# A change to a kernel

A Trainium2 kernel in raw Bass. Each change is traced through the code before it is run; then its result is given, and at the end why.

## The inputs

From the reference program:

~~~python
kernel_name = 'mk_conv_seq_d1_conv_nchw256_r4_8e952e'
~~~

The reference program's inputs, by name, type and shape:

~~~text
x: float32 [32, 64, 16, 16]
L0_conv_dw0_w: float32 [64, 1, 3, 3]
L0_conv_dw0_s: float32 [64]
L0_conv_dw0_b: float32 [64]
L0_conv_f0_w1: float32 [128, 64, 1, 1]
L0_conv_f0_s1: float32 [128]
L0_conv_f0_b1: float32 [128]
L0_conv_f0_w2: float32 [64, 128, 1, 1]
L0_conv_f0_s2: float32 [64]
L0_conv_f0_b2: float32 [64]
L0_conv_wq: float32 [64, 64]
L0_conv_wkv: float32 [128, 64]
L0_conv_pos: float32 [1, 49, 64]
L0_conv_scale_p: float32 [1, 1, 64]
L0_conv_dwc_w: float32 [16, 1, 5, 5]
L0_conv_dwc_b: float32 [16]
L0_conv_proj_w: float32 [64, 64]
L0_conv_proj_b: float32 [64]
L0_conv_dw1_w: float32 [64, 1, 3, 3]
L0_conv_dw1_s: float32 [64]
L0_conv_dw1_b: float32 [64]
L0_conv_f1_w1: float32 [128, 64, 1, 1]
L0_conv_f1_s1: float32 [128]
L0_conv_f1_b1: float32 [128]
L0_conv_f1_w2: float32 [64, 128, 1, 1]
L0_conv_f1_s2: float32 [64]
L0_conv_f1_b2: float32 [64]
~~~

## The kernel

This version passes the check below. Parts that the changes do not touch are left out, as marked.

~~~python
from contextlib import ExitStack
import numpy as np
import concourse.bass as bass
from concourse import mybir
F32 = mybir.dt.float32
BF16 = mybir.dt.bfloat16
ALU = mybir.AluOpType
ACT = mybir.ActivationFunctionType
AX_X = mybir.AxisListType.X
B, C, HW, HID = 32, 64, 16, 128
NH, HD, WR = 4, 16, 7
PX = HW * HW
NG = 8
GP = 2
GC = GP * PX
TOK = WR * HW
NT = 5
TC = 2 * C
PITCH = HW + 1
PROWS = 2 * HW + 1
PADDED = 3 + (PROWS + 2) * PITCH
EPS = 1e-6
CONSTS = [("ident", 128), ("mask_band", 128), ("mask_bot", 128), ("head_mask", NH),
          ("win_band", 3), ("win_bot", 6), ("pos_sel", 256), ("pad_sum", 96), ("pad_of", 256), ("s1", WR * 35)]
WEIGHTS = [("dw0w", 9), ("dw0s", 1), ("dw0b", 1), ("dw1w", 9), ("dw1s", 1), ("dw1b", 1),
# ... lines 26 to 28 left out
def columns(table):
    at, out = 0, {}
    for name, n in table:
        out[name] = (at, at + n)
        at += n
    return out, at
CCOL, CTOT = columns(CONSTS)
WCOL, WTOT = columns(WEIGHTS)
def shape_constants():
    c = np.zeros((128, CTOT), np.float32)
    def put(name):
        a, b = CCOL[name]
        return c[:, a:b]
# ... lines 42 to 74 left out
    s2 = np.zeros((35, HW, TOK), np.float32)
# ... lines 76 to 82 left out
class Count:
    def __init__(self, sem):
        self.sem, self.n = sem, 0
    def mark(self, ins):
        ins.then_inc(self.sem, 1)
        self.n += 1
        return self.n
def window_block_kernel(nc, x, weights, consts, s2_in, out):
    PE_TAPS = [[0, 2], [0, 2, 6]]
    TAPS = [[t for t in range(9) if t not in PE_TAPS[s]] for s in range(2)]
    x_v = x.rearrange("(g j a) c h w -> g (a c) j (h w)", j=GP, a=2)
    out_v = out.rearrange("(g j a) c h w -> g (a c) j (h w)", j=GP, a=2)
    with ExitStack() as ctx:
        def sb(name, *shape, dt=F32):
            return ctx.enter_context(nc.sbuf_tensor(name, list(shape), dt))
        def sem(name):
            return ctx.enter_context(nc.semaphore(name))
        ps = ctx.enter_context(nc.psum_tensor("ps", [128, 8 * 512], F32))
        def bank(k, n=1):
            return ps[:, 512 * k:512 * (k + n)]
        P_DW, P_H, P_QK, P_V = 0, 1, 3, 6
        cst = sb("cst", 128, CTOT)
        wts = sb("wts", 128, WTOT)
        def cc(name, p=128):
            a, b = CCOL[name]
            return cst[0:p, a:b]
        def ww(name, p=128):
            a, b = WCOL[name]
            return wts[0:p, a:b]
# ... lines 112 to 125 left out
        projt = sb("projt", 128, 2, C)
        projc = sb("projc", 128, 1)
# ... lines 128 to 133 left out
        pose = sb("pose", 128, NT, C)
        kpad = sb("kpad", 49, 6, C)
        kpn = sb("kpn", 49, 4)
        padr = sb("padr", 96, C)
        padrhs = sb("padrhs", 96, 8, C, dt=BF16)
        pad_of = sb("pad_of", 96, 2, 128, dt=BF16)
# ... lines 140 to 146 left out
        foc = sb("foc", 128, 2, 20)
        kf = sb("kf", 128, NT, TC)
        vband = sb("vband", 128, NG, 8, C)
        vbot = sb("vbot", 128, NG, 2, C)
        vmb = sb("vmb", 128, 3, 8, C)
        vmt = sb("vmt", 128, 6, 2, C)
        kv = sb("kv", 128, 18, C)
        prod = sb("prod", 128, NT, TC)
        den = sb("den", 128, 5, 40)
        q2 = sb("q2", 128, NT, TC)
        qt = sb("qt", 128, GP, PX)
        y = sb("y", 128, NG, GC)
        w1s = y[:, NG - 1, 0:256].rearrange("p (s n) -> p s n", s=2)
        w2s = y[0:64, NG - 1, 256:512].rearrange("p (s n) -> p s n", s=2)
        rrow = sb("rrow", 35, WR, HD)
        tband = sb("tband", TOK, HD, TOK)
        tbot = sb("tbot", 128, HD, 128)
        fmband = sb("fmband", TOK, NG * 8, C)
        fmbot = sb("fmbot", 128, NG * 2, C)
        s2 = fmband[0:35, 0:HW * TOK // C, :].rearrange("p s c -> p (s c)")
        w_in, c_in, s2_arrived = sem("w_in"), sem("c_in"), sem("s2_arrived")
        x_in = [sem(f"x_in{g}") for g in range(NG)]
        zeroed = sem("zeroed")
        xp_ready, dw_ps, x1_ready = sem("xp_ready"), sem("dw_ps"), sem("x1_ready")
        h_ps, h_ready, f_ps, res_ready = sem("h_ps"), sem("h_ready"), sem("f_ps"), sem("res_ready")
        qk_ps, v_ps, tq_ready, kraw_ready, tk_ready = sem("qk_ps"), sem("v_ps"), sem("tq_ready"), sem("kraw_ready"), sem("tk_ready")
        krelu_ready = sem("krelu_ready")
        half2_ready, half6_ready = sem("half2_ready"), sem("half6_ready")
        sq_ready, t3_ready, s6_ready = sem("sq_ready"), sem("t3_ready"), sem("s6_ready")
        ratio_ready, foc_ready, kf_ready = sem("ratio_ready"), sem("foc_ready"), sem("kf_ready")
        v_ready, vm_ready = sem("v_ready"), sem("vm_ready")
        kv_ps, kv_ready, ks_ps, prod_ready, q2_ready = sem("kv_ps"), sem("kv_ready"), sem("ks_ps"), sem("prod_ready"), sem("q2_ready")
        qt_ps, qt_ready, y_ps, y_ready = sem("qt_ps"), sem("qt_ready"), sem("y_ps"), sem("y_ready")
        fm_ps, fm_ready = sem("fm_ps"), sem("fm_ready")
        tp_ps, ysum_ready, pj_ps = sem("tp_ps"), sem("ysum_ready"), sem("pj_ps")
        stored = sem("stored")
        exp_ready, ln_ready, pad_root, band_matrix = sem("exp_ready"), sem("ln_ready"), sem("pad_root"), sem("band_matrix")
        ffn_ps, vp_ps, spread_ps, projc_ps, inv_ps = sem("ffn_ps"), sem("vp_ps"), sem("spread_ps"), sem("projc_ps"), sem("inv_ps")
        pos_ps, pads_ps, matrix_ps = sem("pos_ps"), sem("pads_ps"), sem("matrix_ps")
        abs_ready, u_ready, scaled, diag_ready, blocks = sem("abs_ready"), sem("u_ready"), sem("scaled"), sem("diag_ready"), sem("blocks")
        inv_ready, pos_ready, spread_ready, e_ready = sem("inv_ready"), sem("pos_ready"), sem("spread_ready"), sem("e_ready")
        pad_ratio, pads_focused, set_up, bottom_matrix = sem("pad_ratio"), sem("pads_focused"), sem("set_up"), sem("bottom_matrix")
        dve_step = sem("dve_step")
        FM_SLOTS = {4: [0], 5: [1, 2], 6: [3, 4], 8: [5], 9: [6, 7], 10: [8, 9]}
        FM_BANK = [1, 1, 2, 1, 2, 1, 1, 2, 3, 4]
        MIXED = NG + 4
        SLOTS = 2 * NG
        AHEAD = 5
        def chunks_before(n):
            return sum(len(chunks) for slot, chunks in FM_SLOTS.items() if slot < n)
        def dw_bank(m):
            return bank(7 if m >= MIXED and m % 2 == 0 else P_DW)
        def turn_bank(g):
            return bank(1 if g < 4 else 3 + g % 2)
        def project_bank(g):
            return bank(2 if g < 4 else 5 + g % 2)
        block = ctx.enter_context(nc.Block())
        def padded(m):
            v = xp[:, m % 2, 1 + PITCH:1 + PITCH + GP * (HW + 1) * PITCH]
            return v.rearrange("p (j h w) -> p j h w", j=GP, w=PITCH)[:, :, 0:HW, 0:HW]
        def tap_rows(m, tap):
            dy, dx = tap // 3 - 1, tap % 3 - 1
            at = 1 + (1 + dy) * PITCH + dx
            return xp[:, m % 2, at:at + PROWS * PITCH].rearrange("p (r w) -> p r w", w=PITCH)[:, :, 0:HW]
        def shifted(m, tap):
            dy, dx = tap // 3 - 1, tap % 3 - 1
            at = 1 + (1 + dy) * PITCH + dx
            full = xp[:, m % 2, :]
            return bass.AP(full.tensor, full.offset + at, [list(full.ap[0]), [(HW + 1) * PITCH, GP], [PITCH, HW], [1, HW]])
        @block.sync
        def _(eng):
            eng.dma_start(wts[:, :], weights).then_inc(w_in, 16)
            for g in range(NG):
                eng.dma_start(xin[:, g, :].rearrange("p (j n) -> p j n", j=GP), x_v[g]).then_inc(x_in[g], 16)
            for g in range(NG):
                eng.wait_ge(res_ready, NG + g + 1)
                eng.dma_start(out_v[g], xin[:, g, :].rearrange("p (j n) -> p j n", j=GP)).then_inc(stored, 16)
            eng.wait_ge(stored, 16 * NG)
        @block.gpsimd
        def _(eng):
            eng.memset(xp[:, :, :], 0.0).then_inc(zeroed, 1)
            eng.memset(w1t[:, :, :, :], 0.0).then_inc(zeroed, 1)
            eng.memset(wqk[:, :, :], 0.0).then_inc(zeroed, 1)
            eng.memset(wv[:, :, :], 0.0).then_inc(zeroed, 1)
            eng.memset(projt[:, :, :], 0.0).then_inc(zeroed, 1)
            eng.memset(ones[:, :], 1.0).then_inc(zeroed, 1)
            eng.memset(tbot[:, :, :], 0.0).then_inc(zeroed, 1)
            eng.wait_ge(c_in, 16)
            eng.wait_ge(e_ready, 1)
            for g in range(NG):
                eng.wait_ge(krelu_ready, g + 1)
                if g >= 2:
                    eng.wait_ge(t3_ready, g - 1)
                    eng.wait_ge(sq_ready, g - 1)
                eng.tensor_tensor(tqk[:, g % 2, :, TC:2 * TC].rearrange("p t (a c) -> p t a c", a=2),
                                  kraw[:, :, :].rearrange("p t (a c) -> p t a c", a=2),
                                  etile[:, :, :].unsqueeze(1).broadcast_to([128, NT, 2, C]), ALU.add).then_inc(tk_ready, 1)
                eng.wait_ge(sq_ready, g + 1)
                eng.wait_ge(tk_ready, g + 1)
                if g >= 2:
                    eng.wait_ge(q2_ready, g - 1)
                eng.tensor_tensor(t3[:, g % 2, :, :], sq[:, :, :], tqk[:, g % 2, :, :], ALU.mult).then_inc(t3_ready, 1)
                if g >= 1:
                    eng.wait_ge(ratio_ready, g)
                halves = sq[:, :, :].rearrange("p t (s c) -> p (t s) c", c=C)
                eng.tensor_tensor(half2[:, :, :], halves[:, :, 0:C // 2], halves[:, :, C // 2:C], ALU.add).then_inc(half2_ready, 1)
                eng.wait_ge(s6_ready, g + 1)
                halves = s6[:, :, :].rearrange("p t (s c) -> p (t s) c", c=C)
                eng.tensor_tensor(halves[:, :, 0:C // 2], halves[:, :, 0:C // 2], halves[:, :, C // 2:C], ALU.add).then_inc(half6_ready, 1)
                eng.wait_ge(v_ready, 2 * (g + 1))
                if g >= 1:
                    eng.wait_ge(kv_ps, g)
                for w in range(3):
                    eng.tensor_scalar(vmb[:, w, :, :], vband[:, g, :, :], cc("win_band")[:, w:w + 1], 0.0,
                                      ALU.mult, ALU.add)
                for w in range(6):
                    last = eng.tensor_scalar(vmt[:, w, :, :], vbot[:, g, :, :], cc("win_bot")[:, w:w + 1], 0.0,
                                             ALU.mult, ALU.add)
                last.then_inc(vm_ready, 1)
        @block.scalar
        def _(eng):
            eng.dma_start(cst[:, :], consts).then_inc(c_in, 16)
            eng.dma_start(s2[:, :], s2_in).then_inc(s2_arrived, 16)
            def pad(g):
                eng.wait_ge(x_in[g], 16)
                if g == 0:
                    eng.wait_ge(zeroed, 1)
                if g >= 2:
                    eng.wait_ge(x1_ready, g - 1)
                    eng.wait_ge(dw_ps, g - 1)
                eng.activation(padded(g), xin[:, g, :].rearrange("p (j h w) -> p j h w", j=GP, h=HW),
                               ACT.Copy).then_inc(xp_ready, 1)
            def hidden(m):
                s = m // NG
                for a in range(2):
                    eng.wait_ge(h_ps, 2 * m + a + 1)
                    if m >= 2 and a == 0:
                        eng.wait_ge(f_ps, m - 1)
                    eng.activation(hid[:, m % 2, a, :], bank(P_H + a), ACT.Relu,
                                   bias=ww(f"f{s}b1")).then_inc(h_ready, 1)
            def take_v(g):
                eng.wait_ge(v_ps, g + 1)
                eng.activation(vband[:, g, :, :], ps[:, 512 * P_V:512 * P_V + 512].rearrange("p (s c) -> p s c", c=C),
                               ACT.Copy).then_inc(v_ready, 1)
                eng.activation(vbot[:, g, :, :], ps[:, 512 * P_V + 512:512 * P_V + 640].rearrange("p (s c) -> p s c", c=C),
                               ACT.Copy).then_inc(v_ready, 1)
            def relu_k(g):
                eng.wait_ge(kraw_ready, g + 1)
                eng.activation(kraw[:, :, :], kraw[:, :, :], ACT.Relu).then_inc(krelu_ready, 1)
            def squares(g):
                eng.wait_ge(tq_ready, g + 1)
                eng.wait_ge(tk_ready, g + 1)
                if g >= 1:
                    eng.wait_ge(ratio_ready, g)
                eng.activation(sq[:, :, :], tqk[:, g % 2, :, :], ACT.Square).then_inc(sq_ready, 1)
            def sixth(g):
                eng.wait_ge(t3_ready, g + 1)
                if g >= 1:
                    eng.wait_ge(ratio_ready, g)
                eng.activation(s6[:, :, :], t3[:, g % 2, :, :], ACT.Square).then_inc(s6_ready, 1)
            def ratio(g):
                eng.wait_ge(ratio_ready, g + 1)
                eng.activation(foc[:, g % 2, :], nrm[:, 3, :], ACT.Sqrt).then_inc(foc_ready, 1)
            def take_qt(g):
                eng.wait_ge(qt_ps, g + 1)
                eng.activation(qt[:, :, :], bank(P_V).rearrange("p (j n) -> p j n", j=GP), ACT.Copy).then_inc(qt_ready, 1)
            def take_kv(g):
                eng.wait_ge(kv_ps, g + 1)
                if g >= 1:
                    eng.wait_ge(y_ps, g)
                src = ps[:, 512 * P_QK:512 * P_QK + 1536].rearrange("p (k n) -> p k n", k=3)[:, :, 0:384]
                for h in range(NH):
                    last = eng.activation(kv[:, :, :].rearrange("p (k s) c -> p k (s c)", k=3)[:, :, h:384:NH],
                                          src[:, :, h:384:NH], ACT.Copy, scale=cc("head_mask")[:, h:h + 1])
                last.then_inc(kv_ready, 1)
            def take_y(g):
                eng.wait_ge(y_ps, g + 1)
                eng.activation(y[:, g, :], bank(P_V + 1), ACT.Copy).then_inc(y_ready, 1)
            def take_fm(c):
                eng.wait_ge(fm_ps, c + 1)
                half, part = divmod(c, 5)
                if part < 4:
                    src = bank(FM_BANK[c])[0:TOK].rearrange("p (d s h) -> p s d h", d=4, h=NH)
                    dst = fmband[:, 32 * half:32 * half + 32, 16 * part:16 * part + 16]
                else:
                    src = bank(FM_BANK[c]).rearrange("p (d s h) -> p s d h", d=HD, h=NH)
                    dst = fmbot[:, 8 * half:8 * half + 8, :]
                eng.activation(dst.rearrange("p s (d h) -> p s d h", h=NH), src, ACT.Copy).then_inc(fm_ready, 1)
            pad(0)
            eng.wait_ge(abs_ready, 1)
            eng.activation(sp[:, 1:2], sp[:, 0:1], ACT.Exp, scale=-1.0).then_inc(exp_ready, 1)
            eng.wait_ge(u_ready, 1)
            eng.activation(sp[:, 3:4], sp[:, 2:3], ACT.Ln).then_inc(ln_ready, 1)
            eng.wait_ge(pad_ratio, 1)
            eng.activation(kpn[:, 2:3], kpn[:, 3:4], ACT.Sqrt).then_inc(pad_root, 1)
            for n in range(SLOTS):
                g1, g2 = n - 1, n - 2
                if 0 <= g1 < NG:
                    relu_k(g1)
                    squares(g1)
                    take_v(g1)
                if n + 1 < NG:
                    pad(n + 1)
                if 0 <= g2 < NG:
                    take_kv(g2)
                if 0 <= g1 < NG:
                    sixth(g1)
                hidden(n)
                if 0 <= g2 < NG:
                    take_qt(g2)
                for c in FM_SLOTS.get(n, []):
                    take_fm(c)
                if 0 <= g1 < NG:
                    ratio(g1)
                if 0 <= g2 < NG:
                    take_y(g2)
                if n == 0:
                    eng.wait_ge(matrix_ps, 1)
                    for q in range(4):
                        src = bank(3 + q)[0:TOK, 0:448].rearrange("p (x y d) -> p d y x", x=4, y=WR)
                        dst = tband[:, :, :].rearrange("p d (y x) -> p d y x", x=HW)[:, :, :, 4 * q:4 * q + 4]
                        last = eng.activation(dst, src, ACT.Copy)
                    last.then_inc(band_matrix, 1)
        @block.tensor
        def _(eng):
            def conv(m):
                s, g = divmod(m, NG)
                eng.wait_ge(xp_ready, m + 1)
                if m == MIXED:
                    eng.wait_ge(y_ready, NG)
                elif m > MIXED:
                    eng.wait_ge(res_ready, m - 1)
                elif m >= 1:
                    eng.wait_ge(res_ready, m)
                taps = PE_TAPS[s]
                for i, tap in enumerate(taps):
                    last = eng.matmul(dw_bank(m), diag[:, 2 * s + i, :], shifted(m, tap), start=(i == 0), stop=(i == len(taps) - 1))
                last.then_inc(dw_ps, 1)
            def ffn1(m):
                s = m // NG
                eng.wait_ge(x1_ready, m + 1)
                if m >= 1:
                    eng.wait_ge(h_ready, 2 * m)
                if m > min(FM_SLOTS):
                    eng.wait_ge(fm_ready, chunks_before(m))
                if NG <= m + 1 < NG + 4:
                    eng.wait_ge(xp_ready, m + 2)
                for a in range(2):
                    eng.matmul(bank(P_H + a), w1t[:, s, a, :], x1[:, m % 2, :], start=True, stop=True).then_inc(h_ps, 1)
            def ffn2(m):
                s = m // NG
                for a in range(2):
                    eng.wait_ge(h_ready, 2 * m + a + 1)
                    last = eng.matmul(dw_bank(m)[64 * a:64 * a + 64], w2t[:, s, :], hid[:, m % 2, a, :], start=True, stop=True)
                last.then_inc(f_ps, 1)
            def by_token(g, o, w, n):
                for t in range(4):
                    at = PX * (t % 2) + TOK * (t // 2)
                    eng.matmul(ps[:, o + n * t:o + n * t + n], x2[:, g, at:at + 128], w, start=True, stop=True)
                for j in range(GP):
                    at = PX * j + PX - 64
                    last = eng.matmul(ps[64 * j:64 * j + 64, o + 4 * n:o + 5 * n], x2[:, g, at:at + 64], w,
                                      start=True, stop=True)
                return last
            def project_qk(g):
                eng.wait_ge(res_ready, g + 1)
                if g >= 2:
                    eng.wait_ge(kv_ready, g - 1)
                by_token(g, 512 * P_QK, wqk[:, :, :].rearrange("p s c -> p (s c)"), 2 * TC).then_inc(qk_ps, 1)
            def project_v(g):
                if g >= 1:
                    eng.wait_ge(prod_ready, g)
                by_token(g, 512 * P_V, wv[:, :, :].rearrange("p s c -> p (s c)"), TC).then_inc(v_ps, 1)
            def key_value(g):
                eng.wait_ge(kf_ready, g + 1)
                eng.wait_ge(vm_ready, g + 1)
                if g + 1 < NG:
                    eng.wait_ge(kraw_ready, g + 2)
                    eng.wait_ge(tq_ready, g + 2)
                for t in range(4):
                    b, j = divmod(t, 2)
                    for a in range(2):
                        o = 512 * (P_QK + j) + 192 * b
                        eng.matmul(ps[64 * a:64 * a + 64, o:o + 192], kf[:, t, 64 * a:64 * a + 64],
                                   vmb[:, :, 2 * t + a, :], start=True, stop=True)
                for a in range(2):
                    o = 512 * (P_QK + 2)
                    last = eng.matmul(ps[64 * a:64 * a + 64, o:o + 384], kf[:, 4, 64 * a:64 * a + 64],
                                      vmt[:, :, a, :], start=True, stop=True)
                last.then_inc(kv_ps, 1)
            def key_sum(g):
                eng.wait_ge(kf_ready, g + 1)
                eng.wait_ge(v_ready, 2 * (g + 1))
                if g >= 1:
                    eng.wait_ge(qt_ready, g)
                    eng.wait_ge(y_ready, g)
                o = 512 * P_V
                eng.matmul(ps[:, o:o + 512], cc("mask_band"), kf[:, 0:4, :].rearrange("p t c -> p (t c)"), start=True, stop=False)
                eng.matmul(ps[:, o:o + 512], pad_of[:, 0, :], padrhs[:, :, :].rearrange("p s c -> p (s c)"),
                           start=False, stop=True)
                eng.matmul(ps[:, o + 512:o + 640], cc("mask_bot"), kf[:, 4, :], start=True, stop=False)
                eng.matmul(ps[:, o + 512:o + 640], pad_of[:, 1, :],
                           padrhs[:, 0:2, :].rearrange("p s c -> p (s c)"), start=False, stop=True).then_inc(ks_ps, 1)
            def turn_q(g):
                eng.wait_ge(q2_ready, g + 1)
                eng.wait_ge(v_ready, 2 * min(g + 2, NG))
                v = bank(P_V).rearrange("p (j n) -> p j n", j=GP)
                eng.transpose(v[:, :, PX - 64:PX], q2[:, 4, :], ident)
                for t in range(4):
                    b, j = divmod(t, 2)
                    last = eng.transpose(v[:, j, TOK * b:TOK * b + TOK], q2[0:TOK, t, :], cc("ident", TOK)[:, 0:TOK])
                last.then_inc(qt_ps, 1)
            def attend(g):
                eng.wait_ge(kv_ready, g + 1)
                eng.wait_ge(qt_ready, g + 1)
                for j in range(GP):
                    for wy in range(3):
                        for wx in range(3):
                            slot = 8 * 0 + (6 * j + 3 * wy + wx if wy < 2 else 12 + 3 * j + wx)
                            ry, rx = slice(WR * wy, min(WR * wy + WR, HW)), slice(WR * wx, min(WR * wx + WR, HW))
                            for a in range(2):
                                p = slice(64 * a, 64 * a + 64)
                                src = qt[p, j, :].rearrange("p (h w) -> p h w", w=HW)[:, ry, rx]
                                dst = ps[p, 512 * (P_V + 1) + PX * j:512 * (P_V + 1) + PX * j + PX]
                                dst = dst.rearrange("p (h w) -> p h w", w=HW)[:, ry, rx]
                                last = eng.matmul(dst, kv[p, slot, :], src, start=True, stop=True)
                last.then_inc(y_ps, 1)
            def window_conv(c):
# ... lines 475 to 488 left out
                else:
                    for dc in range(HD):
                        last = eng.matmul(out_ps[:, 32 * dc:32 * dc + 32], tbot[:, dc, :],
                                          vbot[:, gs, :, NH * dc:NH * dc + NH].rearrange("p g s h -> p (g s) h"),
                                          start=True, stop=True)
                last.then_inc(fm_ps, 1)
            def turn_fm(g):
                eng.wait_ge(fm_ready, chunks_before(g + NG - 1))
                eng.wait_ge(h_ready, 2 * (g + NG - 1))
                if g >= 6:
                    eng.wait_ge(ysum_ready, g - 1)
                v = turn_bank(g).rearrange("p (j n) -> p j n", j=GP)
                eng.transpose(v[:, :, PX - 64:PX], fmbot[:, 2 * g:2 * g + 2, :].rearrange("p s c -> p (s c)"), ident)
                for t in range(4):
                    b, j = divmod(t, 2)
                    s = 8 * g + 2 * t
                    last = eng.transpose(v[:, j, TOK * b:TOK * b + TOK],
                                         fmband[:, s:s + 2, :].rearrange("p s c -> p (s c)"), cc("ident", TOK)[:, 0:TOK])
                last.then_inc(tp_ps, 1)
            def project(g):
                eng.wait_ge(ysum_ready, g + 1)
                if g >= 6:
                    eng.wait_ge(xp_ready, NG + g - 1)
                eng.matmul(project_bank(g), projt[:, :, :].rearrange("p a c -> p (a c)"), y[:, g, :],
                           start=True, stop=True).then_inc(pj_ps, 1)
            eng.wait_ge(c_in, 16)
            eng.wait_ge(diag_ready, 1)
            conv(0)
            eng.wait_ge(scaled, 1)
            for s in range(2):
                eng.transpose(bank(3)[:, 128 * s:128 * s + 128], w1s[:, s, :], ident)
            for s in range(2):
                last = eng.transpose(bank(3)[:, 256 + 64 * s:320 + 64 * s], w2s[:, s, :], cc("ident", 64)[:, 0:64])
            last.then_inc(ffn_ps, 1)
            eng.transpose(bank(4)[:, 0:64], ww("wv", 64), cc("ident", 64)[:, 0:64])
            eng.transpose(bank(4)[:, 64:128], ww("proj", 64), cc("ident", 64)[:, 0:64]).then_inc(vp_ps, 1)
            for y_out in range(WR):
                last = eng.matmul(bank(7)[0:35, HD * y_out:HD * y_out + HD],
                                  cc("s1", 25)[:, 35 * y_out:35 * y_out + 35], ww("dwcw", 25), start=True, stop=True)
            last.then_inc(spread_ps, 1)
            eng.wait_ge(inv_ready, 1)
            eng.wait_ge(zeroed, 6)
            eng.transpose(bank(5)[:, 0:128], wqks[:, :], ident)
            eng.matmul(bank(5)[:, 128:192], ones[:, :], dinv[:, :], start=True, stop=True).then_inc(inv_ps, 1)
            eng.wait_ge(blocks, 1)
            eng.matmul(bank(6)[:, 0:1], projt[:, :, :].rearrange("p a c -> p (a c)"), ww("dwcb"),
                       start=True, stop=True).then_inc(projc_ps, 1)
            ffn1(0)
            eng.wait_ge(pos_ready, 1)
            for k in range(2):
                last = eng.matmul(bank(5)[:, 256 + 64 * k:320 + 64 * k], cc("pos_sel", 49)[:, 128 * k:128 * k + 128],
                                  kpad[:, 0, :], start=True, stop=True)
            last.then_inc(pos_ps, 1)
            ffn2(0)
            eng.wait_ge(pads_focused, 1)
            eng.matmul(bank(7)[0:96, 384:448], cc("pad_sum", 49), kpad[:, 5, :], start=True, stop=True).then_inc(pads_ps, 1)
            eng.wait_ge(s2_arrived, 16)
            eng.wait_ge(set_up, 1)
            for x_out in range(HW):
                o = 112 * (x_out % 4)
                last = eng.matmul(bank(3 + x_out // 4)[0:TOK, o:o + 112], s2[:, TOK * x_out:TOK * x_out + TOK],
                                  rrow[:, :, :].rearrange("p y d -> p (y d)"), start=True, stop=True)
            last.then_inc(matrix_ps, 1)
            for n in range(1, SLOTS):
                g1, g2, c = n - 1, n - 2, n + 1 - NG
                if n == 1:
                    eng.wait_ge(band_matrix, 1)
                if 0 <= g1 < NG:
                    project_qk(g1)
                if 0 <= g2 < NG:
                    key_sum(g2)
                if 0 <= c < NG:
                    turn_fm(c)
                conv(n)
                if 0 <= g1 < NG:
                    project_v(g1)
                if 0 <= g2 < NG:
                    key_value(g2)
                if 0 <= c < NG:
                    project(c)
                ffn1(n)
                if 0 <= g2 < NG:
                    turn_q(g2)
                ffn2(n)
                for k in FM_SLOTS.get(n, []):
# ... lines 574 to 577 left out
        def _(eng):
            step = Count(dve_step)
            def link(ins):
                eng.wait_ge(dve_step, step.mark(ins))
            def fold(s):
                link(eng.tensor_scalar(dwf[:, s, :], ww(f"dw{s}w"), ww(f"dw{s}s"), None, ALU.mult))
                link(eng.tensor_scalar(dwf[:, s, 4:5], dwf[:, s, 4:5], 1.0, None, ALU.add))
            def diagonals(s):
                for i, tap in enumerate(PE_TAPS[s]):
                    last = eng.tensor_scalar(diag[:, 2 * s + i, :], ident, dwf[:, s, tap:tap + 1], None, ALU.mult)
                return last
            def tap(m, i):
                s = m // NG
                k = TAPS[s][i]
                a = acc[:, m % 2, :].rearrange("p (r w) -> p r w", w=HW)
                w = dwf[:, s, k:k + 1]
                if i == 0:
                    eng.wait_ge(xp_ready, m + 1)
                    step.mark(eng.tensor_scalar(a, tap_rows(m, k), w, ww(f"dw{s}b"), ALU.mult, ALU.add))
                else:
                    eng.wait_ge(dve_step, step.last)
                    step.mark(eng.scalar_tensor_tensor(a, tap_rows(m, k), w, a, ALU.mult, ALU.add))
                step.last = step.n
            def combine(m):
                eng.wait_ge(dw_ps, m + 1)
                eng.wait_ge(dve_step, step.last)
                if m >= 2:
                    eng.wait_ge(h_ps, 2 * (m - 1))
                full = acc[:, m % 2, :]
                a = bass.AP(full.tensor, full.offset, [list(full.ap[0]), [(HW + 1) * HW, GP], [1, PX]])
                eng.tensor_tensor(x1[:, m % 2, :].rearrange("p (j n) -> p j n", j=GP),
                                  dw_bank(m).rearrange("p (j n) -> p j n", j=GP), a, ALU.add).then_inc(x1_ready, 1)
            def residual(m):
                s, g = divmod(m, NG)
                eng.wait_ge(f_ps, m + 1)
                eng.wait_ge(x1_ready, m + 1)
                dst = x2[:, g, :] if s == 0 else xin[:, g, :]
                eng.scalar_tensor_tensor(dst, dw_bank(m), ww(f"f{s}b2"), x1[:, m % 2, :], ALU.add, ALU.add)\
                   .then_inc(res_ready, 1)
            def q_t(g):
                eng.wait_ge(qk_ps, g + 1)
                if g >= 2:
                    eng.wait_ge(t3_ready, g - 1)
                src = ps[:, 512 * P_QK:512 * P_QK + 1280].rearrange("p (t n) -> p t n", t=NT)
                e = etile[:, :, :].rearrange("p a c -> p (a c)").unsqueeze(1).broadcast_to([128, NT, TC])
                eng.scalar_tensor_tensor(tqk[:, g % 2, :, 0:TC], src[:, :, 0:TC], 0.0, e, ALU.max, ALU.add)\
                   .then_inc(tq_ready, 1)
            def k_raw(g):
                eng.wait_ge(qk_ps, g + 1)
                if g >= 1:
                    eng.wait_ge(tk_ready, g)
                src = ps[:, 512 * P_QK:512 * P_QK + 1280].rearrange("p (t n) -> p t n", t=NT)
                eng.tensor_tensor(kraw[:, :, :].rearrange("p t (a c) -> p t a c", a=2),
                                  src[:, :, TC:2 * TC].rearrange("p t (a c) -> p t a c", a=2),
                                  pose[:, :, :].unsqueeze(2).broadcast_to([128, NT, 2, C]), ALU.add).then_inc(kraw_ready, 1)
            def norm2(g):
                eng.wait_ge(half2_ready, g + 1)
                step.mark(eng.tensor_reduce(nrm[:, 0, :], half2[:, :, :], AX_X, ALU.add))
            def norm6(g):
                eng.wait_ge(half6_ready, g + 1)
                link(eng.tensor_reduce(nrm[:, 1, :], s6[:, :, :].rearrange("p t (s c) -> p (t s) c", c=C)[:, :, 0:C // 2], AX_X, ALU.add))
                link(eng.reciprocal(nrm[:, 2, :], nrm[:, 1, :]))
                eng.tensor_tensor(nrm[:, 3, :], nrm[:, 0, :], nrm[:, 2, :], ALU.mult).then_inc(ratio_ready, 1)
            def ratio_of(g, qk, n):
                f = foc[:, g % 2, :].rearrange("p (t s a) -> p t s a", s=2, a=2)[:, :, qk, :]
                return f.unsqueeze(3).broadcast_to([128, NT, 2, n])
            def k_focus(g):
                eng.wait_ge(foc_ready, g + 1)
                if g >= 1:
                    eng.wait_ge(kv_ps, g)
                eng.tensor_tensor(kf[:, :, :].rearrange("p t (a c) -> p t a c", a=2),
                                  t3[:, g % 2, :, TC:2 * TC].rearrange("p t (a c) -> p t a c", a=2),
                                  ratio_of(g, 1, C), ALU.mult).then_inc(kf_ready, 1)
# ... lines 651 to 658 left out
                def by_head(k):
                    return den[:, k, :].rearrange("p (t a h) -> p t a h", t=NT, a=2)
# ... lines 661 to 665 left out
            def q_final(g):
                eng.wait_ge(dve_step, step.den)
                if g >= 1:
                    eng.wait_ge(qt_ps, g)
                r = den[:, 4, :].rearrange("p (t s) -> p t s", t=NT).unsqueeze(3).broadcast_to([128, NT, 8, HD])
                eng.tensor_tensor(q2[:, :, :].rearrange("p t (s c) -> p t s c", c=HD),
                                  t3[:, g % 2, :, 0:TC].rearrange("p t (s c) -> p t s c", c=HD), r, ALU.mult)\
                   .then_inc(q2_ready, 1)
            def add_fm(g):
                eng.wait_ge(tp_ps, g + 1)
                eng.wait_ge(y_ready, g + 1)
                eng.tensor_tensor(y[:, g, :], y[:, g, :], turn_bank(g), ALU.add).then_inc(ysum_ready, 1)
            def attended(g):
                m = NG + g
                eng.wait_ge(pj_ps, g + 1)
                eng.wait_ge(dw_ps, m - 1)
                eng.wait_ge(x1_ready, m - 1)
                for j in range(GP):
                    last = eng.scalar_tensor_tensor(padded(m)[:, j], project_bank(g)[:, PX * j:PX * j + PX]
                                                    .rearrange("p (h w) -> p h w", w=HW), projc[:, 0:1],
                                                    x2[:, g, PX * j:PX * j + PX].rearrange("p (h w) -> p h w", w=HW),
                                                    ALU.add, ALU.add)
                last.then_inc(xp_ready, 1)
            eng.wait_ge(w_in, 16)
            link(eng.tensor_scalar(sp[:, 4:5], ww("scale"), -1.0, None, ALU.mult))
            eng.tensor_tensor(sp[:, 0:1], ww("scale"), sp[:, 4:5], ALU.max).then_inc(abs_ready, 1)
            fold(0)
            eng.wait_ge(c_in, 16)
            diagonals(0).then_inc(diag_ready, 1)
            for s in range(2):
                eng.tensor_scalar(w1s[:, s, :], ww(f"w1_{s}"), ww(f"f{s}s1"), None, ALU.mult)
                last = eng.tensor_scalar(w2s[:, s, :], ww(f"w2_{s}", 64), ww(f"f{s}s2", 64), None, ALU.mult)
            last.then_inc(scaled, 1)
            eng.wait_ge(exp_ready, 1)
            eng.tensor_scalar(sp[:, 2:3], sp[:, 1:2], 1.0, None, ALU.add).then_inc(u_ready, 1)
            eng.wait_ge(u_ready, 1)
            for i in range(3):
                tap(0, i)
            link(eng.tensor_scalar(sp[:, 5:6], sp[:, 2:3], 1.0, None, ALU.subtract))
            link(eng.tensor_scalar(sp[:, 6:7], sp[:, 5:6], 0.0, None, ALU.is_equal))
            link(eng.tensor_tensor(sp[:, 5:6], sp[:, 5:6], sp[:, 6:7], ALU.add))
            link(eng.reciprocal(sp[:, 5:6], sp[:, 5:6]))
            link(eng.tensor_tensor(sp[:, 5:6], sp[:, 5:6], sp[:, 1:2], ALU.mult))
            eng.wait_ge(ln_ready, 1)
            link(eng.tensor_tensor(sp[:, 6:7], sp[:, 3:4], sp[:, 6:7], ALU.add))
            link(eng.tensor_tensor(sp[:, 6:7], sp[:, 6:7], sp[:, 5:6], ALU.mult))
            link(eng.scalar_tensor_tensor(sp[:, 7:8], ww("scale"), 0.0, sp[:, 6:7], ALU.max, ALU.add))
            link(eng.reciprocal(inv[:, :], sp[:, 7:8]))
            eng.tensor_scalar(wqks[:, :], ww("wqk"), inv[:, 0:1], None, ALU.mult)
            eng.tensor_scalar(dinv[:, :], cc("ident", 64)[:, 0:64], inv[0:64, 0:1], None, ALU.mult).then_inc(inv_ready, 1)
            eng.wait_ge(zeroed, 7)
            eng.wait_ge(vp_ps, 1)
            for a in range(2):
                p = slice(64 * a, 64 * a + 64)
                for s in range(2):
                    eng.tensor_copy(w1t[p, s, a, :], bank(3)[p, 128 * s:128 * s + 128])
                eng.tensor_copy(wv[p, a, :], bank(4)[p, 0:64])
                eng.tensor_copy(projt[p, a, :], bank(4)[p, 64:128])
            eng.tensor_copy(w2t[:, :, :], bank(3)[:, 256:384].rearrange("p (s c) -> p s c", s=2)).then_inc(blocks, 1)
            for i in range(3, len(TAPS[0])):
                tap(0, i)
            combine(0)
            eng.wait_ge(inv_ps, 1)
            for a in range(2):
                p = slice(64 * a, 64 * a + 64)
                eng.tensor_copy(wqk[p, a:a + 3:2, :], bank(5)[p, 0:128].rearrange("p (s c) -> p s c", s=2))
            link(eng.tensor_copy(bc[:, :], bank(5)[:, 128:192]))
            eng.tensor_tensor(kpad[:, 0, :], ww("pos", 49), bc[0:49, :], ALU.mult).then_inc(pos_ready, 1)
            for a in range(2):
                last = eng.tensor_scalar(etile[:, a, :], bc[:, :], EPS, None, ALU.mult)
            last.then_inc(e_ready, 1)
            link(eng.tensor_scalar(kpad[:, 1, :], ww("pos", 49), 0.0, EPS, ALU.max, ALU.add))
            link(eng.tensor_tensor(kpad[:, 2, :], kpad[:, 1, :], bc[0:49, :], ALU.mult))
            link(eng.tensor_tensor(kpad[:, 3, :], kpad[:, 2, :], kpad[:, 2, :], ALU.mult))
            link(eng.tensor_reduce(kpn[:, 0:1], kpad[:, 3, :], AX_X, ALU.add))
            link(eng.tensor_tensor(kpad[:, 4, :], kpad[:, 2, :], kpad[:, 3, :], ALU.mult))
            link(eng.tensor_tensor(kpad[:, 3, :], kpad[:, 4, :], kpad[:, 4, :], ALU.mult))
            link(eng.tensor_reduce(kpn[:, 1:2], kpad[:, 3, :], AX_X, ALU.add))
            link(eng.reciprocal(kpn[:, 1:2], kpn[:, 1:2]))
            eng.tensor_tensor(kpn[:, 3:4], kpn[:, 0:1], kpn[:, 1:2], ALU.mult).then_inc(pad_ratio, 1)
            eng.wait_ge(spread_ps, 1)
            eng.tensor_copy(rrow[:, :, :], bank(7)[0:35, 0:WR * HD].rearrange("p (y d) -> p y d", d=HD))
            eng.wait_ge(projc_ps, 1)
            eng.tensor_tensor(projc[:, :], bank(6)[:, 0:1], ww("projb"), ALU.add)
            eng.tensor_copy(pad_of[:, :, :], cc("pad_of", 96).rearrange("p (k n) -> p k n", k=2))
            residual(0)
            for i in range(AHEAD):
                tap(1, i)
            eng.wait_ge(pad_root, 1)
            eng.tensor_scalar(kpad[:, 5, :], kpad[:, 4, :], kpn[:, 2:3], None, ALU.mult).then_inc(pads_focused, 1)
            eng.wait_ge(pos_ps, 1)
            for t in range(NT):
                k = t // 4
                eng.tensor_copy(pose[:, t, :], bank(5)[:, 256 + 64 * k:320 + 64 * k])
            eng.wait_ge(pads_ps, 1)
            link(eng.tensor_copy(padr[:, :], bank(7)[0:96, 384:448]))
            link(eng.tensor_copy(padrhs[:, 0, :], padr[:, :]))
            for rest in ((32, 64), (64,)):
                for at in rest:
                    p = slice(at, at + 32)
                    link(eng.tensor_tensor(padr[p, :], padr[p, :], padrhs[p, 0, :], ALU.subtract))
                    link(eng.tensor_copy(padrhs[p, 0, :], padr[p, :]))
            for s in range(1, 8):
                last = eng.tensor_copy(padrhs[:, s, :], padrhs[:, 0, :])
            last.then_inc(set_up, 1)
            fold(1)
            diagonals(1)
            for n in range(1, SLOTS):
                g1, g2, c = n - 1, n - 2, n + 1 - NG
                taps = len(TAPS[n // NG])
                ahead = list(range(AHEAD)) if n + 1 < SLOTS else []
                if n > MIXED:
                    residual(n - 1)
                if 0 <= c < NG:
                    add_fm(c)
                if 0 <= g1 < NG:
                    k_raw(g1)
                    q_t(g1)
                if n == 2:
                    eng.wait_ge(band_matrix, 1)
                    eng.tensor_copy(tbot[32:64, :, 32:64], tband[0:32, :, 0:32])
                    eng.tensor_copy(tbot[96:128, :, 96:128], tband[0:32, :, 0:32]).then_inc(bottom_matrix, 1)
                if 0 <= g2 < NG:
                    q_scale(g2)
                for i in range(AHEAD, taps):
                    tap(n, i)
                if 0 <= c < NG:
                    attended(c)
                combine(n)
                if 0 <= g2 < NG:
                    q_final(g2)
                if 0 <= g1 < NG:
                    norm2(g1)
                for i in ahead[0:2]:
                    tap(n + 1, i)
                if 0 <= g1 < NG:
                    norm6(g1)
                if n < MIXED:
                    residual(n)
                for i in ahead[2:]:
                    tap(n + 1, i)
                if 0 <= g1 < NG:
                    k_focus(g1)
            residual(SLOTS - 1)
def kernel(**inputs):
# ... lines 811 to 813 left out
    dt = f["x"].dtype
    consts, s2 = shape_constants()
    order = np.arange(C).reshape(NH, HD).T.ravel()
    w = np.zeros((128, WTOT), dt)
    def put(name, value, times=1):
        a, b = WCOL[name]
        value = value.reshape(value.shape[0], -1)
        for k in range(times):
            n = value.shape[0]
            w[n * k:n * k + n, a:a + value.shape[1]] = value
        return w[:, a:b]
    def put_twice(name, value):
        a, b = WCOL[name]
        n = value.shape[1]
        w[0:value.shape[0], a:a + n] = value
        w[0:value.shape[0], a + n:b] = value
# ... lines 830 to 849 left out
    aps = [nc.dram_tensor(n, a.shape, mybir.dt.from_np(a.dtype), kind="ExternalInput").ap() for n, a in arrays.items()]
    out = nc.dram_tensor("out", f["x"].shape, F32, kind="ExternalOutput").ap()
# ... lines 852 to 855 left out
~~~

## The check

Each version is built for the chip and then run in the instruction-level simulator with its race detector on. The run must end, and the outputs must be finite and agree with the reference within bounds. A version can fail by a data race, a semaphore race, a deadlock, NaN or inf, wrong values, a read of memory that it has not written, or a refusal by the build. The simulator fills memory that was never written with NaN and refuses most reads of bytes that still belong to an earlier tile.

## Change 1, to the kernel above

~~~diff
--- before.py
+++ after.py
@@ -183,11 +183,13 @@
         exp_ready, ln_ready, pad_root, band_matrix = sem("exp_ready"), sem("ln_ready"), sem("pad_root"), sem("band_matrix")
         ffn_ps, vp_ps, spread_ps, projc_ps, inv_ps = sem("ffn_ps"), sem("vp_ps"), sem("spread_ps"), sem("projc_ps"), sem("inv_ps")
         pos_ps, pads_ps, matrix_ps = sem("pos_ps"), sem("pads_ps"), sem("matrix_ps")
+        rows_ready, pos_read, projc_read = sem("rows_ready"), sem("pos_read"), sem("projc_read")
         abs_ready, u_ready, scaled, diag_ready, blocks = sem("abs_ready"), sem("u_ready"), sem("scaled"), sem("diag_ready"), sem("blocks")
         inv_ready, pos_ready, spread_ready, e_ready = sem("inv_ready"), sem("pos_ready"), sem("spread_ready"), sem("e_ready")
         pad_ratio, pads_focused, set_up, bottom_matrix = sem("pad_ratio"), sem("pads_focused"), sem("set_up"), sem("bottom_matrix")
         dve_step = sem("dve_step")
         FM_SLOTS = {4: [0], 5: [1, 2], 6: [3, 4], 8: [5], 9: [6, 7], 10: [8, 9]}
+        MATRIX_BANK = [6, 7, 1, 2]
         FM_BANK = [1, 1, 2, 1, 2, 1, 1, 2, 3, 4]
         MIXED = NG + 4
         SLOTS = 2 * NG
@@ -332,20 +334,30 @@
                     src = bank(FM_BANK[c]).rearrange("p (d s h) -> p s d h", d=HD, h=NH)
                     dst = fmbot[:, 8 * half:8 * half + 8, :]
                 eng.activation(dst.rearrange("p s (d h) -> p s d h", h=NH), src, ACT.Copy).then_inc(fm_ready, 1)
+            def take_matrix():
+                for q in range(4):
+                    eng.wait_ge(matrix_ps, q + 1)
+                    src = bank(MATRIX_BANK[q])[0:TOK, 0:448].rearrange("p (x y d) -> p d y x", x=4, y=WR)
+                    dst = tband[:, :, :].rearrange("p d (y x) -> p d y x", x=HW)[:, :, :, 4 * q:4 * q + 4]
+                    last = eng.activation(dst, src, ACT.Copy)
+                last.then_inc(band_matrix, 1)
             pad(0)
             eng.wait_ge(abs_ready, 1)
             eng.activation(sp[:, 1:2], sp[:, 0:1], ACT.Exp, scale=-1.0).then_inc(exp_ready, 1)
             eng.wait_ge(u_ready, 1)
             eng.activation(sp[:, 3:4], sp[:, 2:3], ACT.Ln).then_inc(ln_ready, 1)
-            eng.wait_ge(pad_ratio, 1)
-            eng.activation(kpn[:, 2:3], kpn[:, 3:4], ACT.Sqrt).then_inc(pad_root, 1)
+            eng.wait_ge(spread_ps, 1)
+            eng.activation(rrow[:, :, :], bank(4)[0:35, 128:128 + WR * HD].rearrange("p (y d) -> p y d", d=HD),
+                           ACT.Copy).then_inc(rows_ready, 1)
+            pad(1)
+            take_matrix()
             for n in range(SLOTS):
                 g1, g2 = n - 1, n - 2
                 if 0 <= g1 < NG:
                     relu_k(g1)
                     squares(g1)
                     take_v(g1)
-                if n + 1 < NG:
+                if 1 <= n and n + 1 < NG:
                     pad(n + 1)
                 if 0 <= g2 < NG:
                     take_kv(g2)
@@ -361,12 +373,13 @@
                 if 0 <= g2 < NG:
                     take_y(g2)
                 if n == 0:
-                    eng.wait_ge(matrix_ps, 1)
-                    for q in range(4):
-                        src = bank(3 + q)[0:TOK, 0:448].rearrange("p (x y d) -> p d y x", x=4, y=WR)
-                        dst = tband[:, :, :].rearrange("p d (y x) -> p d y x", x=HW)[:, :, :, 4 * q:4 * q + 4]
-                        last = eng.activation(dst, src, ACT.Copy)
-                    last.then_inc(band_matrix, 1)
+                    eng.wait_ge(pos_ps, 1)
+                    for t in range(NT):
+                        k = t // 4
+                        last = eng.activation(pose[:, t, :], bank(5)[:, 256 + 64 * k:320 + 64 * k], ACT.Copy)
+                    last.then_inc(pos_read, 1)
+                    eng.wait_ge(pad_ratio, 1)
+                    eng.activation(kpn[:, 2:3], kpn[:, 3:4], ACT.Sqrt).then_inc(pad_root, 1)
         @block.tensor
         def _(eng):
             def conv(m):
@@ -436,6 +449,8 @@
                 last.then_inc(kv_ps, 1)
             def key_sum(g):
                 eng.wait_ge(kf_ready, g + 1)
+                if g == 0:
+                    eng.wait_ge(set_up, 1)
                 eng.wait_ge(v_ready, 2 * (g + 1))
                 if g >= 1:
                     eng.wait_ge(qt_ready, g)
@@ -523,16 +538,25 @@
             eng.transpose(bank(4)[:, 0:64], ww("wv", 64), cc("ident", 64)[:, 0:64])
             eng.transpose(bank(4)[:, 64:128], ww("proj", 64), cc("ident", 64)[:, 0:64]).then_inc(vp_ps, 1)
             for y_out in range(WR):
-                last = eng.matmul(bank(7)[0:35, HD * y_out:HD * y_out + HD],
+                last = eng.matmul(bank(4)[0:35, 128 + HD * y_out:128 + HD * y_out + HD],
                                   cc("s1", 25)[:, 35 * y_out:35 * y_out + 35], ww("dwcw", 25), start=True, stop=True)
             last.then_inc(spread_ps, 1)
             eng.wait_ge(inv_ready, 1)
             eng.wait_ge(zeroed, 6)
             eng.transpose(bank(5)[:, 0:128], wqks[:, :], ident)
             eng.matmul(bank(5)[:, 128:192], ones[:, :], dinv[:, :], start=True, stop=True).then_inc(inv_ps, 1)
+            eng.wait_ge(s2_arrived, 16)
+            eng.wait_ge(rows_ready, 1)
+            for q in range(4):
+                for k in range(4):
+                    x_out = 4 * q + k
+                    last = eng.matmul(bank(MATRIX_BANK[q])[0:TOK, 112 * k:112 * k + 112], s2[:, TOK * x_out:TOK * x_out + TOK],
+                                      rrow[:, :, :].rearrange("p y d -> p (y d)"), start=True, stop=True)
+                last.then_inc(matrix_ps, 1)
             eng.wait_ge(blocks, 1)
-            eng.matmul(bank(6)[:, 0:1], projt[:, :, :].rearrange("p a c -> p (a c)"), ww("dwcb"),
+            eng.matmul(bank(5)[:, 448:449], projt[:, :, :].rearrange("p a c -> p (a c)"), ww("dwcb"),
                        start=True, stop=True).then_inc(projc_ps, 1)
+            eng.wait_ge(band_matrix, 1)
             ffn1(0)
             eng.wait_ge(pos_ready, 1)
             for k in range(2):
@@ -540,21 +564,17 @@
                                   kpad[:, 0, :], start=True, stop=True)
             last.then_inc(pos_ps, 1)
             ffn2(0)
-            eng.wait_ge(pads_focused, 1)
-            eng.matmul(bank(7)[0:96, 384:448], cc("pad_sum", 49), kpad[:, 5, :], start=True, stop=True).then_inc(pads_ps, 1)
-            eng.wait_ge(s2_arrived, 16)
-            eng.wait_ge(set_up, 1)
-            for x_out in range(HW):
-                o = 112 * (x_out % 4)
-                last = eng.matmul(bank(3 + x_out // 4)[0:TOK, o:o + 112], s2[:, TOK * x_out:TOK * x_out + TOK],
-                                  rrow[:, :, :].rearrange("p y d -> p (y d)"), start=True, stop=True)
-            last.then_inc(matrix_ps, 1)
             for n in range(1, SLOTS):
                 g1, g2, c = n - 1, n - 2, n + 1 - NG
                 if n == 1:
-                    eng.wait_ge(band_matrix, 1)
+                    eng.wait_ge(pos_read, 1)
+                    eng.wait_ge(projc_read, 1)
                 if 0 <= g1 < NG:
                     project_qk(g1)
+                if n == 1:
+                    eng.wait_ge(pads_focused, 1)
+                    eng.matmul(bank(P_V + 1)[0:96, 448:512], cc("pad_sum", 49), kpad[:, 5, :],
+                               start=True, stop=True).then_inc(pads_ps, 1)
                 if 0 <= g2 < NG:
                     key_sum(g2)
                 if 0 <= c < NG:
@@ -734,6 +754,8 @@
             for a in range(2):
                 last = eng.tensor_scalar(etile[:, a, :], bc[:, :], EPS, None, ALU.mult)
             last.then_inc(e_ready, 1)
+            for i in range(2):
+                tap(1, i)
             link(eng.tensor_scalar(kpad[:, 1, :], ww("pos", 49), 0.0, EPS, ALU.max, ALU.add))
             link(eng.tensor_tensor(kpad[:, 2, :], kpad[:, 1, :], bc[0:49, :], ALU.mult))
             link(eng.tensor_tensor(kpad[:, 3, :], kpad[:, 2, :], kpad[:, 2, :], ALU.mult))
@@ -743,33 +765,26 @@
             link(eng.tensor_reduce(kpn[:, 1:2], kpad[:, 3, :], AX_X, ALU.add))
             link(eng.reciprocal(kpn[:, 1:2], kpn[:, 1:2]))
             eng.tensor_tensor(kpn[:, 3:4], kpn[:, 0:1], kpn[:, 1:2], ALU.mult).then_inc(pad_ratio, 1)
-            eng.wait_ge(spread_ps, 1)
-            eng.tensor_copy(rrow[:, :, :], bank(7)[0:35, 0:WR * HD].rearrange("p (y d) -> p y d", d=HD))
             eng.wait_ge(projc_ps, 1)
-            eng.tensor_tensor(projc[:, :], bank(6)[:, 0:1], ww("projb"), ALU.add)
-            eng.tensor_copy(pad_of[:, :, :], cc("pad_of", 96).rearrange("p (k n) -> p k n", k=2))
+            eng.tensor_tensor(projc[:, :], bank(5)[:, 448:449], ww("projb"), ALU.add).then_inc(projc_read, 1)
             residual(0)
-            for i in range(AHEAD):
-                tap(1, i)
             eng.wait_ge(pad_root, 1)
             eng.tensor_scalar(kpad[:, 5, :], kpad[:, 4, :], kpn[:, 2:3], None, ALU.mult).then_inc(pads_focused, 1)
-            eng.wait_ge(pos_ps, 1)
-            for t in range(NT):
-                k = t // 4
-                eng.tensor_copy(pose[:, t, :], bank(5)[:, 256 + 64 * k:320 + 64 * k])
-            eng.wait_ge(pads_ps, 1)
-            link(eng.tensor_copy(padr[:, :], bank(7)[0:96, 384:448]))
-            link(eng.tensor_copy(padrhs[:, 0, :], padr[:, :]))
-            for rest in ((32, 64), (64,)):
-                for at in rest:
-                    p = slice(at, at + 32)
-                    link(eng.tensor_tensor(padr[p, :], padr[p, :], padrhs[p, 0, :], ALU.subtract))
-                    link(eng.tensor_copy(padrhs[p, 0, :], padr[p, :]))
-            for s in range(1, 8):
-                last = eng.tensor_copy(padrhs[:, s, :], padrhs[:, 0, :])
-            last.then_inc(set_up, 1)
-            fold(1)
-            diagonals(1)
+            for i in range(2, AHEAD):
+                tap(1, i)
+            def pads():
+                eng.tensor_copy(pad_of[:, :, :], cc("pad_of", 96).rearrange("p (k n) -> p k n", k=2))
+                eng.wait_ge(pads_ps, 1)
+                link(eng.tensor_copy(padr[:, :], bank(P_V + 1)[0:96, 448:512]))
+                link(eng.tensor_copy(padrhs[:, 0, :], padr[:, :]))
+                for rest in ((32, 64), (64,)):
+                    for at in rest:
+                        p = slice(at, at + 32)
+                        link(eng.tensor_tensor(padr[p, :], padr[p, :], padrhs[p, 0, :], ALU.subtract))
+                        link(eng.tensor_copy(padrhs[p, 0, :], padr[p, :]))
+                for s in range(1, 8):
+                    last = eng.tensor_copy(padrhs[:, s, :], padrhs[:, 0, :])
+                last.then_inc(set_up, 1)
             for n in range(1, SLOTS):
                 g1, g2, c = n - 1, n - 2, n + 1 - NG
                 taps = len(TAPS[n // NG])
@@ -792,6 +807,11 @@
                 if 0 <= c < NG:
                     attended(c)
                 combine(n)
+                if n == 1:
+                    pads()
+                if n == 3:
+                    fold(1)
+                    diagonals(1)
                 if 0 <= g2 < NG:
                     q_final(g2)
                 if 0 <= g1 < NG:
~~~

### Trace

1. Hunks in order.
- New semaphores rows_ready, pos_read, projc_read; MATRIX_BANK = [6, 7, 1, 2].
- Scalar: take_matrix() copies those banks into tband, waiting matrix_ps q+1. The rrow copy moves here from Vector and reads bank 4. pad(1) and take_matrix() precede the loop. The pose copies and the kpn Sqrt come after hidden(0).
- Tensor: key_sum(0) waits set_up. The spread matmuls move from bank 7 to bank 4, columns 128:240. The matrix matmuls move up after inv_ps, with four increments. projc moves to bank(5)[:, 448:449]. band_matrix is waited before ffn1(0). Trip n=1 waits pos_read and projc_read. The pad sum goes to bank(7)[0:96, 448:512] after project_qk(0).
- Vector: tap(1,0..1) earlier; projc read increments projc_read; pads() after combine(1); fold(1), diagonals(1) after combine(3).

2. Bank 4 in the set-up. Tensor writes columns 0:128 by two transposes, `then_inc(vp_ps, 1)`, then issues the seven spread matmuls into 128:240 with no wait, `then_inc(spread_ps, 1)`. Vector reads `bank(4)[p, 0:64]` and `bank(4)[p, 64:128]` after `wait_ge(zeroed, 7)` and `wait_ge(vp_ps, 1)`. Can Vector's read overlap the spread matmuls? After `scaled`, Vector waits exp_ready, runs three taps and the sp chain, and increments inv_ready. No spread_ps wait is among them. Vector learns nothing from Tensor beyond vp_ps, so the TensorE writes on partitions 0:35 are unordered with the copy on partitions 0:64. They share quadrants 0 and 1 of bank 4.

3. Scalar on bank 4. Scalar reads `bank(4)[0:35, 128:240]` after `wait_ge(spread_ps, 1)`, which closes its read after the write. Is it ordered against Vector's copies? Scalar's earlier waits on Vector are abs_ready and u_ready, both incremented before those copies. Vector does not wait rows_ready, and its inv_ps wait comes after the copies. The Trainium skill, PSUM — Partial Sum Buffer, states that two engines on one bank and quadrant at once collide, reads against reads included, even on disjoint columns. This is a second unordered pair on bank 4.

4. Bank 5 in the set-up. Tensor writes 0:192 and increments inv_ps. Vector reads `bank(5)[p, 0:128]` and `bank(5)[:, 128:192]` after combine(0) and `wait_ge(inv_ps, 1)`. Tensor now writes `bank(5)[:, 448:449]` after only s2_arrived, rows_ready and `wait_ge(blocks, 1)`. blocks is incremented before combine(0), so before those reads. Vector waits projc_ps only later. Nothing orders the projc matmul against the wqk and bc copies, on all four quadrants. In the earlier version this column was in bank 6.

5. Later on bank 5. The pos matmuls into 256:384 wait pos_ready, which Vector increments after `link(eng.tensor_copy(bc...))`; that closes them against the bc read. Vector's read of 448:449 waits projc_ps only, and the pos matmuls are issued after projc, so that read is unordered with them by its own waits. Scalar's pose copies read 256:384 after pos_ps, then Scalar waits pad_ratio. Vector increments pad_ratio and next reads column 448 without waiting pos_read. Scalar read and Vector read of bank 5 are unordered too.

6. pose. Scalar now writes `pose[:, t, :]`; Vector reads it in k_raw(0) after `wait_ge(qk_ps, 1)`. project_qk(0) follows `wait_ge(pos_read, 1)`, so the chain holds. Vector also waited pad_root, incremented by Scalar after the copies. project_qk(0) overwrites banks 3 to 5 (1280 columns from 1536): pos_read and projc_read cover bank 5, and rows_ready and blocks cover banks 3 and 4.

7. Matrix banks. q=0..3 write banks 6, 7, 1, 2, columns 0:448, matrix_ps 1..4, matched by take_matrix's waits q+1. rrow is written under rows_ready before the matmuls. ffn1(0) writes banks 1 and 2 after `wait_ge(band_matrix, 1)`, attached to the last activation. The Trainium skill, PSUM — Partial Sum Buffer, calls the ScalarE queue strict FIFO. Banks 6 and 7 are next written in trip 1, after the same wait, so this reuse is covered.

8. Deadlock in the set-up? Scalar: rrow needs spread_ps, which needs scaled and, through conv(0), xp_ready 1 from pad(0). pad(1) waits x_in[1] and makes xp_ready 2. take_matrix needs inv_ready from Vector, which needs ln_ready, issued earlier. hidden(0) needs h_ps, from ffn1(0), needing x1_ready from combine(0), needing dw_ps 1: available. Vector's tap(1,0) needs xp_ready 2: given. pad_ratio follows; residual(0) needs f_ps, from ffn2(0) after pos_ready and h_ready. pad_root follows pos_ps and pad_ratio. The chain completes.

9. Trip n=1. Tensor: project_qk(0), pad sum into bank 7 448:512 (pads_ps), conv(1), project_v(0) writing bank 6 and bank 7 columns 0:128 (o+4·128 = 3584 to 3712). Vector's pads() reads `bank(P_V + 1)[0:96, 448:512]` after combine(1) (dw_ps 2) and pads_ps. project_v(0) is issued right after conv(1), and for g=0 it has no wait. Its write into bank 7 is unordered with that read. Scalar's take_v(0) reads bank 7 0:128 after v_ps 1, also unordered with Vector's read. key_sum(0) waits set_up before it reads pad_of and padrhs and writes bank 7, which closes that pair. set_up needs only pads_ps and dw_ps 2, so no cycle forms.

10. fold(1), diagonals(1) at n=3 write diag slots 2, 3, 4 and dwf[:, 1]; stage 0 reads slots 0 and 1. conv(8) waits res_ready 8, incremented much later by Vector; tap(8, i) is on Vector behind many linked steps. The loop's pad calls run pad(2) to pad(7), so xp_ready still counts 8 before attended(0). tap(1,0..1) use acc slot 1 with `step.last` kept across the links; the later wait is already met.

11. window_conv and q_scale are partly left out and are not traced.

12. Weighing. Byte-level reads after writes appear closed, and the semaphores count out, so values and completion are expected to hold. The new layout, however, leaves several pairs of engines unordered on one bank and quadrant. First met: bank 4 (steps 2, 3). Next: bank 5 (steps 4, 5). Last: bank 7 (step 9). The missing order exists on every schedule. The Trainium skill does not say whether the race detector flags disjoint columns of one bank, which leaves some room for a pass. The forecast is a PSUM bank conflict, first on bank 4.

Verdict before the run: it fails with a data race (chance of passing: 33 in 100).

### Result

The version failed with a data race.

~~~text
PsumBankConflict: PSUM bank conflict (core 0): DVE READ(ps) and the earlier PE WRITE(ps) both use PSUM bank 4, partitions 0-31, and nothing orders them: the earlier instruction is PE instruction #15 and engine DVE is only synchronized with PE instructions through #8.
Prior Instruction I-627 :  PE Matmult out=[dt.float32@ps_set+2272:[[4096, 35], [1, 16]]] in=[dt.float32@wts_set+33:[[1009, 25], [1, 16]], dt.float32@cst_set+1215:[[1250, 25], [1, 35]]] start_tensor_calc=True stop_tensor_calc=True tile_size=(32, 64) tile_position=(0, 0)  update:S[spread_ps]++1
Current Instruction I-1723 : DVE TensorCopy out=[dt.float32@wv_bd_set:[[128, 64], [1, 64]]] in=[dt.float32@ps_set+2048:[[4096, 64], [1, 64]]] 
~~~

## Trying a fix

Step 2 found it: PE #15, I-627, writes bank 4 columns 224:240 and increments spread_ps; DVE I-1723 reads columns 0:64, synchronized only through #8, which vp_ps covers. Waiting for rows_ready also cures step 3; steps 4, 5 and 9 need their own order.

~~~diff
--- before.py
+++ after.py
@@ -185,4 +185,5 @@
         pos_ps, pads_ps, matrix_ps = sem("pos_ps"), sem("pads_ps"), sem("matrix_ps")
         rows_ready, pos_read, projc_read = sem("rows_ready"), sem("pos_read"), sem("projc_read")
+        pads_read = sem("pads_read")
         abs_ready, u_ready, scaled, diag_ready, blocks = sem("abs_ready"), sem("u_ready"), sem("scaled"), sem("diag_ready"), sem("blocks")
         inv_ready, pos_ready, spread_ready, e_ready = sem("inv_ready"), sem("pos_ready"), sem("spread_ready"), sem("e_ready")
@@ -428,4 +429,6 @@
                 by_token(g, 512 * P_QK, wqk[:, :, :].rearrange("p s c -> p (s c)"), 2 * TC).then_inc(qk_ps, 1)
             def project_v(g):
+                if g == 0:
+                    eng.wait_ge(pads_read, 1)
                 if g >= 1:
                     eng.wait_ge(prod_ready, g)
@@ -555,9 +558,9 @@
                 last.then_inc(matrix_ps, 1)
             eng.wait_ge(blocks, 1)
-            eng.matmul(bank(5)[:, 448:449], projt[:, :, :].rearrange("p a c -> p (a c)"), ww("dwcb"),
-                       start=True, stop=True).then_inc(projc_ps, 1)
             eng.wait_ge(band_matrix, 1)
             ffn1(0)
             eng.wait_ge(pos_ready, 1)
+            eng.matmul(bank(5)[:, 448:449], projt[:, :, :].rearrange("p a c -> p (a c)"), ww("dwcb"),
+                       start=True, stop=True).then_inc(projc_ps, 1)
             for k in range(2):
                 last = eng.matmul(bank(5)[:, 256 + 64 * k:320 + 64 * k], cc("pos_sel", 49)[:, 128 * k:128 * k + 128],
@@ -736,4 +739,5 @@
             eng.wait_ge(zeroed, 7)
             eng.wait_ge(vp_ps, 1)
+            eng.wait_ge(rows_ready, 1)
             for a in range(2):
                 p = slice(64 * a, 64 * a + 64)
@@ -767,4 +771,5 @@
             eng.tensor_tensor(kpn[:, 3:4], kpn[:, 0:1], kpn[:, 1:2], ALU.mult).then_inc(pad_ratio, 1)
             eng.wait_ge(projc_ps, 1)
+            eng.wait_ge(pos_read, 1)
             eng.tensor_tensor(projc[:, :], bank(5)[:, 448:449], ww("projb"), ALU.add).then_inc(projc_read, 1)
             residual(0)
@@ -776,5 +781,6 @@
                 eng.tensor_copy(pad_of[:, :, :], cc("pad_of", 96).rearrange("p (k n) -> p k n", k=2))
                 eng.wait_ge(pads_ps, 1)
-                link(eng.tensor_copy(padr[:, :], bank(P_V + 1)[0:96, 448:512]))
+                eng.tensor_copy(padr[:, :], bank(P_V + 1)[0:96, 448:512]).then_inc(pads_read, 1)
+                eng.wait_ge(pads_read, 1)
                 link(eng.tensor_copy(padrhs[:, 0, :], padr[:, :]))
                 for rest in ((32, 64), (64,)):
~~~

rows_ready puts Vector behind the spread matmuls and Scalar's read. After pos_ready, projc follows the bc copy; pos_read holds Vector behind the pos matmuls and pose copies. pads_read puts project_v(0) behind the padr copy. New waits could deadlock, but hidden(0) and the pose copies need nothing from Vector after pos_ready, and conv(1) precedes the held project_v(0). Left-out lines and a hidden second fault remain the risk. Chance of passing: 85 in 100.

The patched version passed the check.

The run confirms that the patched version passes, with the bank 4 conflict gone. It does not test the bank 5 and bank 7 hunks singly, and the version was not run on a chip. By the code the patch cures the fault. It gives up overlap: `residual(0)` now follows Scalar's `pose` copies, `project_v(0)` follows the `padr` copy after `combine(1)`, and the projc matmul follows `ffn1(0)`. The wait on `vp_ps` is now redundant.

## Why change 1 failed

The deciding rule comes from the Trainium skill, PSUM — Partial Sum Buffer: two engines on one bank and quadrant at once raise a collision even on disjoint columns, and the colliding reader mostly gets wrong data. A chip would be harmed when the two overlap. No wait rules that out, and how often they overlap was not measured. Before the change the spread results went to bank 7, so the transposes were the only set-up writes to bank 4 before Vector's copies.

The trace in hindsight. Step 2 decided it. The message settles the doubt of step 12: the detector flags disjoint columns of one bank and quadrant. In the patched version Scalar's `rrow` read of step 3 comes before Vector's copies, and the pairs of steps 4, 5 and 9 are ordered by `pos_ready`, `pos_read` and `pads_read`. No run showed those pairs failing, since the check stopped at bank 4; that they were unordered rests on the code. Step 11 left window_conv and q_scale untraced; no finding rested on them.

To carry over. When a matmul output is moved into spare columns of a PSUM bank already in use, list the accesses to that bank and quadrant, and check that each one is ordered against the new write and against the new read wherever the two engines differ, and against the new write also where both are TensorE writes from different row tiles of one tiling mode. The order may come through a chain of semaphores and queue order; disjoint columns do not protect.
